# A change to a kernel

A Trainium2 kernel in raw Bass. Each change is traced through the code before it is run; then its result is given, and at the end why.

## The inputs

From the reference program:

~~~python
kernel_name = 'mk_hybrid_d2_jaxref_r8_8c9f8e'
~~~

The reference program's inputs, by name, type and shape:

~~~text
L0_attn_a_x: float32 [1, 1024, 256]
L0_attn_a_Wq: float32 [16, 256, 16]
L0_attn_a_bq: float32 [16, 16]
L0_attn_a_Wk: float32 [16, 256, 16]
L0_attn_a_bk: float32 [16, 16]
L0_attn_a_Wv: float32 [16, 256, 16]
L0_attn_a_bv: float32 [16, 16]
L0_attn_a_Wo: float32 [256, 256]
L0_attn_a_bo: float32 [256]
L0_attn_b_wq: float32 [2048, 256]
L0_attn_b_bq: float32 [2048]
L0_attn_b_wk: float32 [2048, 256]
L0_attn_b_bk: float32 [2048]
L0_attn_b_wv: float32 [2048, 256]
L0_attn_b_bv: float32 [2048]
L0_attn_b_gq: float32 [2048]
L0_attn_b_gk: float32 [2048]
L0_attn_b_w_mix: float32 [1, 5]
L0_attn_b_wo: float32 [256, 2048]
L0_attn_b_bo: float32 [256]
L0_ffn_wg_router: float32 [32, 256]
L0_ffn_w_gate: float32 [32, 256, 176]
L0_ffn_w_up: float32 [32, 256, 176]
L0_ffn_w_down: float32 [32, 176, 256]
L0_ffn_ws_gate: float32 [256, 352]
L0_ffn_ws_up: float32 [256, 352]
L0_ffn_ws_down: float32 [352, 256]
L1_attn_a_w_qkv: float32 [256, 288]
L1_attn_a_b_qkv: float32 [288]
L1_attn_a_w_fc: float32 [256, 256]
L1_attn_a_b_fc: float32 [256]
L1_attn_b_Wqkv_w: float32 [4096, 256]
L1_attn_b_Wqkv_b: float32 [4096]
L1_attn_b_lambda_q1: float32 [128]
L1_attn_b_lambda_k1: float32 [128]
L1_attn_b_lambda_q2: float32 [128]
L1_attn_b_lambda_k2: float32 [128]
L1_attn_b_subln_w: float32 [256]
L1_attn_b_out_w: float32 [256, 2048]
L1_attn_b_out_b: float32 [256]
L1_ffn_ln1_w: float32 [256]
L1_ffn_ln2_w: float32 [256]
L1_ffn_kv_d_w: float32 [256, 64]
L1_ffn_q_d_w: float32 [256, 64]
L1_ffn_k_u_w: float32 [64, 128]
L1_ffn_v_u_w: float32 [64, 256]
L1_ffn_q_u_w: float32 [64, 128]
L1_ffn_rope_k_w: float32 [256, 128]
L1_ffn_rope_q_w: float32 [64, 128]
L1_ffn_o_w: float32 [256, 256]
L1_ffn_sh_gate: float32 [256, 128]
L1_ffn_sh_up: float32 [256, 128]
L1_ffn_sh_down: float32 [128, 256]
L1_ffn_r_gate: float32 [7, 256, 128]
L1_ffn_r_up: float32 [7, 256, 128]
L1_ffn_r_down: float32 [7, 128, 256]
L1_ffn_router_w: float32 [256, 7]
L1_ffn_router_b: float32 [7]
~~~

## The kernel

This version passes the check below. Parts that the changes do not touch are left out, as marked.

~~~python
from contextlib import ExitStack
import math
import numpy as np
import concourse.bass as bass
from concourse import mybir
F32 = mybir.dt.float32
BF16 = mybir.dt.bfloat16
U32 = mybir.dt.uint32
I32 = mybir.dt.int32
ALU = mybir.AluOpType
ACT = mybir.ActivationFunctionType
X_AXIS = mybir.AxisListType.X
P = 128
T = 1024
NT = T // P
D = 256
C = D // P
H = 16
# ... lines 19 to 25 stand in the diff
ROWS_M = ROWS + 3
E0, F0, K0 = 32, 176, 6
FH = F0 // 2
CAP = 2 * (T * K0 // E0)
CT = CAP // P
SLOTS = E0 * CAP
FS = 2 * F0
NS = FS // FH
DROPPED = 65536.0
# ... lines 35 to 47 left out
    def __init__(self, sem, base=0):
        self.sem, self.base = sem, base
    def at(self, n):
        return n + self.base
class Kernel:
# ... lines 53 to 60 left out
    def freed(self, name):
        if name not in self.counts:
            c = self.count(name)
            c.base = CREDIT
            self.credited.append(c)
# ... lines 66 to 79 left out
class Steps:
# ... lines 81 to 86 left out
    def wait(self, n=None):
        self.eng.wait_ge(self.count.sem, self.count.at(self.offset + (self.n if n is None else n)))
# ... lines 89 to 96 left out
def constants_stage(k):
    nc, d = k.nc, k.dram
    loaded, late = k.count("constants_loaded"), k.count("late_constants")
    with Stage(k) as st:
# ... lines 101 to 104 left out
        def _(sp):
# ... lines 106 to 108 left out
            sp.dma_start(k.iota[:], d["c_iota"]).then_inc(late.sem, 16)
            sp.dma_start(k.sel[:], d["c_sel"]).then_inc(late.sem, 16)
# ... lines 111 to 127 left out
def norm_stage(k, src, nat, rms_weight=None, layernorm=True, preload=None):
    nc = k.nc
    stats, spread, rows = k.count("norm_stats"), k.count("norm_spread"), k.count("norm_rows")
    turned, weight = k.count("norm_turned"), k.count("norm_weight")
    steps = k.count("dve_steps")
    rms = rms_weight is not None
    roots = 2 * int(layernorm) + int(rms)
    halves = [range(0, NT // 2), range(NT // 2, NT)]
    with Stage(k) as st:
        bn = k.bn
        mv = st.sb("mv", [P, NT, 2])
        base = st.sb("base", [P, 2, NT])
# ... lines 140 to 151 left out
        def _(dve):
            s = Steps(dve, steps)
            for half in halves:
                if not k.bn_made:
                    for i in half:
                        s.mark(nc.vector.bn_stats(bn[:, i, :], src[:, i, :]))
                    s.wait()
                for i in half:
                    s.mark(nc.vector.bn_aggr(mv[:, i, :], bn[:, i, :]))
                s.wait()
                if layernorm:
                    tiles = slice(half.start, half.stop)
                    nc.vector.tensor_scalar(base[:, 0, tiles], mv[:, tiles, 1], EPS, None, ALU.add).then_inc(stats.sem, 1)
            if layernorm:
                for i in range(NT):
                    if i % (NT // 2) == 0:
                        dve.wait_ge(spread.sem, spread.at(1 + i // (NT // 2)))
# ... lines 169 to 174 left out
            if rms:
# ... lines 176 to 182 left out
                dve.wait_ge(spread.sem, spread.at(roots))
# ... lines 184 to 187 left out
            for n in (1, 3):
                dve.wait_ge(turned.sem, turned.at(n + 1))
# ... lines 190 to 197 left out
        def _(act):
            if rms:
                act.wait_ge(weight.sem, weight.at(16))
            for n in (0, 2):
                act.wait_ge(turned.sem, turned.at(n + 1))
# ... lines 203 to 208 left out
        def _(pool):
            for n in range(roots):
                pool.wait_ge(stats.sem, stats.at(n + 1))
                if n:
                    pool.wait_ge(spread.sem, spread.at(n))
                g = 0 if n < 2 * int(layernorm) else 1
                tiles = slice(n * NT // 2, (n + 1) * NT // 2) if g == 0 else slice(0, NT)
                nc.gpsimd.tensor_tensor(scale[:, g, tiles], base[:, g, tiles], k.minus_half[:, tiles], ALU.pow).then_inc(spread.sem, 1)
        @block.tensor
        def _(pe):
            keep_busy(k, BUSY_NORM)
            for half in range(2):
                for c in range(C):
                    for j in range(4):
                        i = 4 * half + j
                        pe.wait_ge(rows.sem, rows.at(i + 1))
                        last = nc.tensor.transpose(k.ps[:, 2 * half + c, j * P:(j + 1) * P],
                                                   scaled[:, i, c * P:(c + 1) * P], k.ident[:])
                    last.then_inc(turned.sem, 1)
        stats.base += roots
        spread.base += roots
        rows.base += NT
        turned.base += 4
# ... lines 232 to 234 left out
def stack_runs(eng, out, parts, cols, done):
    row = 0
    for part in range(3):
        again = (3 - part) * HD
        eng.dma_start(out[row:row + again, cols], parts[0:3 - part].rearrange("j d h t -> (j d) (h t)")).then_inc(done.sem, 16)
        row += again
def stack_copies(eng, out, parts, cols, done):
    row = 0
    for part in range(3):
        for _ in range(3 - part):
            eng.dma_start(out[row:row + HD, cols], parts[part].rearrange("d h t -> d (h t)")).then_inc(done.sem, 16)
            row += HD
def stack_pair(k, kind, sp, pair, qs, ks, stacked):
    cols, heads = bass.ds(pair * (2 * T), 2 * T), bass.ds(pair * 2, 2)
    if kind == "mqa":
        stack_runs(sp, qs, stack_of(k, "q", heads), cols, stacked)
    else:
        stack_copies(sp, qs, stack_of(k, "q", heads), cols, stacked)
        stack_runs(sp, ks, stack_of(k, "k", heads), cols, stacked)
def stacked_per_pair(kind):
    return 16 * (3 if kind == "mqa" else 6 + 3)
class SmallWeights:
    def __init__(self, k, kind, st):
# ... lines 258 to 266 left out
        else:
            self.w_in = st.sb("w_in", [P, C, 3 * D if kind == "mha" else D + 2 * HD])
            self.b_qk = st.sb("b_qk", [P, 4])
            self.b_v = st.sb("b_v", [P, D if kind == "mha" else HD])
# ... lines 271 to 281 left out
def small_projections(k, kind, weights, qf, kf, v, qs, ks):
    nc, d = k.nc, k.dram
    loaded, made, evac = k.count("small_weights"), k.count("small_products"), k.count("small_copied")
    rooms, swapped, turned = k.count("small_turned"), k.count("rotary_swapped"), k.count("rotary_turned")
    by_act, by_dve = k.count("operand_by_act"), k.count("operand_by_dve")
    first, second, third, rest = (k.count(n) for n in ("part_0", "part_1", "part_2", "part_rest"))
    stored, stacked, shared_stacked = k.count("parts_stored"), k.count("parts_stacked"), k.count("shared_stacked")
    late_stored = k.count("late_parts_stored")
    k_rows = HD if kind == "mqa" else P
# ... lines 291 to 296 left out
    scale = HD ** -0.5
    with Stage(k) as st:
        if kind == "mla":
# ... lines 300 to 302 left out
            turn = st.sb("turn", [P, 2, T])
# ... lines 304 to 331 left out
        def store_part(eng, n, j):
            side, c, _, _ = units[n]
            rows = rows_of(side)
            size = HD // 2 if kind == "mla" else HD
# ... lines 336 to 339 left out
            eng.dma_start(d[side + "_parts"][j, dim:dim + size, head:head + heads, :].rearrange("d h t -> h d t"),
                          parts[side][j][:, c, :]).then_inc((stored if n < EARLY else late_stored).sem, 16)
        @block.sync
        def _(sp):
# ... lines 344 to 346 left out
            sp.wait_ge(stored.sem, stored.at(48 * EARLY))
            if kind == "mqa":
                stack_copies(sp, ks, stack_of(k, "k", bass.ds(0, 1)), slice(0, T), shared_stacked)
# ... lines 350 to 352 left out
        if kind == "mla":
# ... lines 354 to 381 left out
            def _(act):
# ... lines 383 to 399 left out
                for n in range(2):
                    act.wait_ge(made.sem, made.at(9 + n))
                    nc.scalar.copy(v[:, 4 * n:4 * n + 4, :, 0:HD],
                                   k.ps_flat[:, 2 * n * BANK:2 * n * BANK + T].rearrange("p (i h d) -> p i h d", i=4, d=HD))
            @block.vector
            def _(dve):
                def swap(nth, m, bank):
                    dve.wait_ge(made.sem, made.at(nth))
                    nc.vector.tensor_tensor(turn[:, m, :], k.ps_flat[:, bank * BANK:bank * BANK + T], sin[:], ALU.mult)\
                        .then_inc(swapped.sem, 1)
                def add(m, dst):
                    dve.wait_ge(swapped.sem, swapped.at(m + 1))
                    dve.wait_ge(turned.sem, turned.at(m + 1))
                    nc.vector.tensor_tensor(dst[:, 1, :], dst[:, 1, :], turn[:, m, :], ALU.add).then_inc(by_dve.sem, 1)
                nc.vector.memset(v[:, :, :, HD:HD + 1], 1.0)
# ... lines 415 to 428 left out
            def _(pool):
                pool.wait_ge(loaded.sem, loaded.at(16 * n_loads))
                for m, dst in ((0, kf), (1, qf)):
                    pool.wait_ge(evac.sem, evac.at(3 + 3 * m))
                    nc.gpsimd.tensor_tensor(dst[:, 1, :], raw[:, m, :], cos[:], ALU.mult).then_inc(turned.sem, 1)
                pool.wait_ge(turned.sem, turned.at(2))
# ... lines 435 to 438 left out
            turned.base += 2
        else:
            v_cols = D if kind == "mha" else HD
            @block.tensor
            def _(pe):
# ... lines 444 to 453 left out
                v_at = 2 * D if kind == "mha" else D + HD
# ... lines 455 to 464 left out
            def _(dve):
                nc.vector.memset(v[:, :, :, HD:HD + 1], 1.0)
# ... lines 467 to 481 left out
                for n in range(4):
                    dve.wait_ge(rooms.sem, rooms.at(n + 1))
                    for i in range(2):
                        bank = ps[:, n, i * D:i * D + v_cols].rearrange("p (h d) -> p h d", d=HD)
                        nc.vector.tensor_tensor(v[:, 2 * n + i, :, 0:HD], bank, b_v[:].rearrange("p (h d) -> p h d", d=HD), ALU.add)
# ... lines 487 to 512 left out
        stored.base += 48 * EARLY
        late_stored.base += 48 * (U - EARLY)
        shared_stacked.base += 96 * int(kind == "mqa")
def small_attention_stage(k, kind, qs, ks, v, ot, wo, bo, target):
# ... lines 517 to 520 left out
    turned, parts_made, moved = k.count("max_turned"), k.count("max_parts"), k.count("max_moved")
    st_ready, e_ready, masked = k.count("scores_ready"), k.count("exps_ready"), k.count("exps_masked")
    used, copied = k.freed("value_products"), k.freed("head_copied")
    stored = [k.freed(f"head_stored_{u}") for u in range(2)]
    steps, early, zeros = k.count("dve_steps"), k.count("out_early"), k.count("zeros_made")
    ones_made, inv, spread, projected = k.count("sums_cleared"), k.count("out_inverse"), k.count("out_spread"), k.count("out_product")
    pairs, ring, e_ring, ahead = H // 2, 3, 4, 2
    block_at = lambda c, j: (c, j, max(c * BANK, j * P), (c + 1) * BANK - max(c * BANK, j * P))
    plans = [[block_at(0, j) for j in range(4)] + [block_at(1, j) for j in (0, 1, 2, 3, 4, 5, 6, 7)]]
    plans += [[block_at(1, j) for j in (0, 1, 2, 5, 6, 7, 3, 4)] + [block_at(0, j) for j in range(4)]] * (pairs - 1)
    U = len(plans[0])
    tracks = [[(pair, n) for pair in range(x, pairs, 2) for n in range(U)] for x in range(2)]
# ... lines 533 to 537 left out
    N = len(stream)
# ... lines 539 to 541 left out
    for pair, plan in enumerate(plans):
# ... lines 543 to 547 left out
    nth_copy = {h: n for n, h in enumerate(copies)}
    copied_before = {}
    for x in range(2):
        own = [h for h in copies if h[0] % 2 == x]
        copied_before.update({h: nth_copy[own[n - 1]] + 1 for n, h in enumerate(own) if n})
# ... lines 553 to 555 left out
    M = len(tiles)
    rounds = [(0, 0, NT // 2), (0, NT // 2, NT)] + [(pair, 0, NT) for pair in range(1, pairs)]
    R = len(rounds)
    pieces, starts, ends = [], {}, {}
    for r, (pair, first, stop) in enumerate(rounds):
        starts[len(pieces)] = r
        pieces += [(pair, u, *tile) for u in range(2) for tile in tiles if first <= tile[0] < stop]
        ends[len(pieces) - 1] = r
    lead = [sum(p[4] for p in pieces[:n]) for n in range(len(pieces) + 1)]
# ... lines 565 to 607 stand in the diff
            uses[what, m] = use
            use += 1
    USES = use
    with Stage(k) as st:
        zero = st.sb("zero", [P, SLOTS * D // P // ZERO_DMAS]) if kind == "mha" else None
        e = st.sb("e", [P, e_ring, 2, BANK])
        ob = st.sb("ob", [P, 2, BANK])
        raw = st.sb("raw", [P, 2, 2, NT, 2])
        mx = st.sb("mx", [P, 2 * NT])
        neg = st.sb("neg", [2 * NT, P])
        mask = st.sb("mask", [P, BANK])
        sums, inverse = st.sb("sums", [P, P]), st.sb("inverse", [P, P])
# ... lines 620 to 623 left out
        nth_product = {m: n + 1 for n, m in enumerate(m for what, m in order if what == "project")}
        early_loads = 16 if bo is None else 32
# ... lines 626 to 637 left out
        def _(pe):
            def piece(m):
                pair, u, i, col, w = pieces[m]
                if m in starts:
                    pe.wait_ge(stacked.sem, stacked.at(pair * per_pair + per_pair))
                at = (MAX_BANK + uses["piece", m] % ring) * BANK
                pe.wait_ge(freed.sem, freed.at(uses["piece", m] + 1 - ring))
# ... lines 645 to 648 left out
            def turn_maxima(r):
                rows = 2 * (rounds[r][2] - rounds[r][1])
                at = (MAX_BANK + uses["turn", r] % ring) * BANK
                pe.wait_ge(reduced.sem, reduced.at(r + 1))
                pe.wait_ge(freed.sem, freed.at(uses["turn", r] + 1 - ring))
                nc.tensor.transpose(ps[0:rows, at:at + P], mx[:, 0:rows], k.ident[:])\
                    .then_inc(turned.sem, 1)
            def scores(g, u):
                pair, n = stream[g]
                c, j, t0, w = plans[pair][n]
                if u == 0 and g >= ahead:
                    pe.wait_ge(e_ready.sem, e_ready.at(g + 1 - ahead))
                if u == 0 and (n == 0 or (pair, j, c) == (0, 0, 1)):
                    pe.wait_ge(moved.sem, moved.at(pieces_moved((pair + 1 if pair else c) + 1)))
                h, base = 2 * pair + u, (2 * (g % ahead) + u) * BANK
# ... lines 664 to 667 left out
            def values(items):
                for g in items:
# ... lines 670 to 673 left out
                    if g in half_starts and half_starts[g] in copied_before:
                        pe.wait_ge(copied.sem, copied.at(copied_before[half_starts[g]]))
                for g in items:
# ... lines 677 to 679 left out
                    for u in range(2):
                        row = pair % 2 * HALF + u * VROWS
                        last = nc.tensor.matmul(ps[row:row + HD + 1, col:col + w], v[:, j, 0 if shared_k else 2 * pair + u, :],
                                                e[:, g % e_ring, u, 0:w], start=g in half_starts, stop=g in half_ends)
                    last.then_inc(used.sem, 1)
            def spread_inverse(c, n):
                at = (MAX_BANK + uses["spread", (c, n)] % ring) * BANK
                rows = slice(c * HALF, (c + 1) * HALF)
                pe.wait_ge(k.count("late_constants").sem, 32)
                pe.wait_ge(inv.sem, inv.at({(0, 0): 1, (0, 1): 1, (1, 1): 2, (1, 0): 3}[c, n]))
                pe.wait_ge(freed.sem, freed.at(uses["spread", (c, n)] + 1 - ring))
                for q in range(4):
                    last = nc.tensor.matmul(ps[:, at + q * P:at + (q + 1) * P], k.sel[rows, 4 * n + q, c, :], inverse[rows, :],
                                            start=True, stop=True)
                last.then_inc(spread.sem, 1)
            def project(n, chunks):
                at = (MAX_BANK + uses["project", (n, chunks)] % ring) * BANK
                pe.wait_ge(early.sem, early.at(early_loads))
                pe.wait_ge(freed.sem, freed.at(uses["project", (n, chunks)] + 1 - ring))
                pe.wait_ge(freed.sem, freed.at(uses["spread", (chunks[-1], n // 2)] + 1))
                for i in (2 * n, 2 * n + 1):
                    for c in chunks:
                        last = nc.tensor.matmul(ps[:, at + i % 2 * D:at + (i % 2 + 1) * D], ot[:, c, i * P:(i + 1) * P], wo[:, c, :],
# ... lines 703 to 706 left out
            for what, m in order:
                if what == "piece":
                    piece(m)
                elif what == "turn":
                    turn_maxima(m)
                elif what == "scores":
                    scores(*m)
                elif what == "values":
                    values(m)
                elif what == "spread":
                    spread_inverse(*m)
                elif what == "project":
                    project(*m)
# ... lines 720 to 726 stand in the diff
            if kind == "mha":
                act.wait_ge(zeros.sem, 1)
            for g in range(N + ahead):
                if kind == "mha" and g % U == 0 and g < N:
                    rows = d["expert_out"].rearrange("(p a) n -> p (a n)", p=P)
                    width = SLOTS * D // P // ZERO_DMAS
                    for n in range(g // U * (ZERO_DMAS // pairs), (g // U + 1) * (ZERO_DMAS // pairs)):
                        act.dma_start(rows[:, n * width:(n + 1) * width], zero[:]).then_inc(k.count("slots_zeroed").sem, 16)
                if g < N:
# ... lines 736 to 738 left out
                    bank = 2 * (g % ahead)
                    nc.scalar.activation(e[:, g % e_ring, :, 0:w], k.ps[:, bank:bank + 2, 0:w], ACT.Exp).then_inc(e_ready.sem, 1)
                if g % ahead:
                    for before in (g - ahead - 1, g - ahead):
# ... lines 743 to 747 left out
        def _(dve):
            s = Steps(dve, steps)
            def piece(m):
                pair, u, i, col, w = pieces[m]
                at = (MAX_BANK + uses["piece", m] % ring) * BANK
                dve.wait_ge(ready.sem, ready.at(m + 1))
                best, bank = raw[:, pair % 2, u, i, col // BANK:col // BANK + 1], ps[:, at:at + w]
                if col + w == (i + 1) * P:
                    nc.vector.tensor_tensor_reduce(bank, bank, mask[:, BANK - w:BANK], 1.0, -3.0e38, ALU.add, ALU.max, best).then_inc(freed.sem, 1)
                else:
# ... lines 758 to 763 stand in the diff
                        .then_inc(reduced.sem, 1)
            def negate(r):
                rows, at = 2 * (rounds[r][2] - rounds[r][1]), (MAX_BANK + uses["turn", r] % ring) * BANK
                dve.wait_ge(turned.sem, turned.at(r + 1))
                if r:
                    dve.wait_ge(moved.sem, moved.at(pieces_moved(r)))
                found = ps[0:rows, at:at + P]
                nc.vector.tensor_scalar(parts[0][0:rows, :], found, -1.0, None, ALU.mult).then_inc(parts_made.sem, 1)
                dve.wait_ge(parts_made.sem, parts_made.at(r * 3 + 1))
                nc.vector.scalar_tensor_tensor(neg[0:rows, :], found, -1.0, parts[0][0:rows, :], ALU.mult, ALU.subtract).then_inc(freed.sem, 1)
                dve.wait_ge(freed.sem, freed.at(uses["turn", r] + 1))
                nc.vector.tensor_copy(parts[1][0:rows, :], neg[0:rows, :]).then_inc(parts_made.sem, 1)
                dve.wait_ge(parts_made.sem, parts_made.at(r * 3 + 2))
                nc.vector.tensor_tensor(parts[2][0:rows, :], neg[0:rows, :], parts[1][0:rows, :], ALU.subtract)\
# ... lines 778 to 785 stand in the diff
            def normalise(c, n):
                at = (MAX_BANK + uses["spread", (c, n)] % ring) * BANK
                dve.wait_ge(spread.sem, spread.at(nth_spread[c, n]))
                cols = ot[:, c, n * BANK:(n + 1) * BANK]
                nc.vector.tensor_tensor(cols, cols, ps[:, at:at + BANK], ALU.mult).then_inc(freed.sem, 1)
            def add_product(n, chunks):
                at = (MAX_BANK + uses["project", (n, chunks)] % ring) * BANK
                dve.wait_ge(projected.sem, projected.at(nth_product[n, chunks]))
                if bo is not None:
                    s.wait()
                if n < 2 and chunks == (1,):
                    dve.wait_ge(freed.sem, freed.at(uses["project", (n, (0,))] + 1))
                two = target[:, 2 * n:2 * n + 2, :].rearrange("p i n -> p (i n)")
                nc.vector.tensor_tensor(two, two, ps[:, at:at + BANK], ALU.add).then_inc(freed.sem, 1)
            def statistics(n):
                dve.wait_ge(freed.sem, freed.at(uses["project", (n, (0, 1) if n >= 2 else (1,))] + 1))
                for i in (2 * n, 2 * n + 1):
                    nc.vector.bn_stats(k.bn[:, i, :], target[:, i, :])
            nc.vector.memset(sums[:], 1.0).then_inc(ones_made.sem, 1)
# ... lines 805 to 808 left out
            for what, m in order:
                if what == "piece":
                    piece(m)
                elif what == "turn":
                    negate(m)
                elif what == "inverse":
                    inverse_of(m)
                elif what == "spread":
                    normalise(*m)
                elif what == "bias" and bo is not None:
                    dve.wait_ge(early.sem, early.at(early_loads))
                    s.mark(nc.vector.tensor_tensor(target[:], target[:], bc(bo[:].unsqueeze(1), [P, NT, D]), ALU.add))
                elif what == "project":
# ... lines 822 to 827 left out
        def _(sp):
            def move_maxima(r):
                pair, first, stop = rounds[r]
                count = stop - first
                for j in range(3):
                    sp.wait_ge(parts_made.sem, parts_made.at(r * 3 + j + 1))
                    row = qs[ROWS + j:ROWS + j + 1, :]
                    if count == NT:
                        sp.dma_start(row[:, 2 * pair * T:(2 * pair + 2) * T].rearrange("a (r t) -> a r t", t=P), parts[j][0:2 * NT, :]).then_inc(moved.sem, 16)
                    else:
                        for u in range(2):
# ... lines 839 to 876 stand in the diff
        early.base += early_loads
        ones_made.base += 1
        inv.base += 3
        spread.base += 4
        projected.base += len(nth_product)
        stacked.base += per_pair * pairs
        ready.base += len(pieces)
        freed.base += USES
        for n in (reduced, turned):
            n.base += R
        parts_made.base += 3 * R
        moved.base += pieces_moved(R)
        for n in (st_ready, e_ready, used):
# ... lines 890 to 897 stand in the diff
        qs = st.sb("qs", [ROWS_M, H * T], BF16)
        ks = st.sb("ks", [ROWS_M, (1 if shared_k else H) * T], BF16)
        v = st.sb("v", [P, NT, 1 if shared_k else H, HD + 1])
        with Stage(k) as inner:
            weights = SmallWeights(k, kind, inner)
            norm_stage(k, k.x, k.xn, k.dram["ln1"] if kind == "mla" else None, preload=weights.load)
            qf = inner.sb("qf", [P, C, T])
            kf = inner.sb("kf", [P, C, T])
            small_projections(k, kind, weights, qf, kf, v, qs, ks)
        ot = st.sb("ot", [P, C, T])
        wo = st.sb("wo", [P, C, D])
        bo = None if kind == "mla" else st.sb("bo", [P, D])
        small_attention_stage(k, kind, qs, ks, v, ot, wo, bo, k.xn if kind == "mla" else k.x)
# ... lines 911 to 940 left out
def route_stage(k, layer, wr, w_in, w_out, ex):
# ... lines 942 to 944 left out
    chosen, places, stored = k.count("router_chosen"), k.count("router_places"), k.count("token_rows_stored")
    share_ready, tiles_found, lanes_found, scaled = (k.count(n) for n in ("token_shares", "slot_tiles", "slot_lanes", "slot_tiles_scaled"))
    listed, rows_ready = k.count("slots_listed"), k.count("slot_rows_ready")
    made, silu, up, hidden = k.count("shared_products"), k.count("shared_silu"), k.count("shared_up"), k.count("shared_hidden")
# ... lines 949 to 952 left out
    N, TILES = NT * K0, E0 * CT
    units = [(m, n) for m in range(NS) for n in range(2)]
    EARLY, MIDDLE = 3, 5
    with Stage(k) as st:
# ... lines 957 to 973 left out
        def _(sp):
            sp.dma_start(table[:, :, 0:D], k.xn[:]).then_inc(stored.sem, 16)
# ... lines 976 to 979 left out
            sp.dma_start(slot_rows(k)[0:1, :], null_row[:]).then_inc(stored.sem, 16)
            sp.wait_ge(share_ready.sem, share_ready.at(1))
            sp.dma_start(table[:, :, D:XW], dense[:]).then_inc(stored.sem, 16)
        @block.gpsimd
        def _(pool):
# ... lines 985 to 1001 left out
            pool.wait_ge(stored.sem, stored.at(48))
# ... lines 1003 to 1047 left out
        def _(act):
# ... lines 1049 to 1055 left out
            def scale(i):
# ... lines 1057 to 1059 left out
                rows = slice(i * K0, (i + 1) * K0)
# ... lines 1061 to 1071 left out
        def _(dve):
# ... lines 1073 to 1115 left out
            for half in range(2):
                rows = slice(half * N // 2, (half + 1) * N // 2)
# ... lines 1118 to 1142 left out
        stored.base += 48
# ... lines 1144 to 1148 left out
def experts_stage(k, layer, ex):
# ... lines 1150 to 1152 left out
    turned, rows_t, made = k.count("expert_turned"), k.count("expert_rows"), k.count("expert_products")
    silu, hidden, hidden_turned = k.count("expert_silu"), k.count("expert_hidden"), k.count("expert_hidden_turned")
    hidden_t, down = k.count("expert_hidden_copied"), k.count("expert_down")
    copied, placed = k.count("expert_copied"), k.count("expert_rows_placed")
# ... lines 1157 to 1160 left out
    with Stage(k) as st:
# ... lines 1162 to 1170 left out
        def _(sp):
            def load_choice(r, half=0, first=0, stop=NT):
# ... lines 1173 to 1175 left out
                sp.wait_ge(fetched[(r + half) % 3].sem, fetched[(r + half) % 3].at(16 * ((r + half) // 3)))
                row = (layer * K0 + r) * T
                sp.dma_start(choices[:, r, first:stop, :], d["expert_out"][row + first * P:row + stop * P, :].rearrange("(i p) n -> p i n", p=P))\
                    .then_inc(fetched[(r + half) % 3].sem, 16)
# ... lines 1180 to 1191 left out
        def _(pool):
            for e in range(1, AHEAD):
                ex.fetch_rows(nc.gpsimd, e)
            for e in range(E0):
                u = e % OUT_BUFFERS
                pool.wait_ge(placed.sem, placed.at(e + 1))
                for nth, s in enumerate(OUT_ORDER):
                    n = e * CT + s
                    pool.wait_ge(copied.sem, copied.at(e * CT + nth + 1))
# ... lines 1201 to 1206 left out
        def _(pe):
            def turn_rows(e):
# ... lines 1209 to 1216 left out
                last.then_inc(turned.sem, 1)
            def turn_hidden(e):
                pe.wait_ge(hidden.sem, hidden.at(e + 1))
                if e:
                    pe.wait_ge(hidden_t.sem, hidden_t.at(e))
                    pe.wait_ge(copied.sem, copied.at((e - 1) * CT + 1))
# ... lines 1223 to 1239 left out
            def project(e):
# ... lines 1241 to 1243 left out
                if e:
                    pe.wait_ge(copied.sem, copied.at(e * CT))
# ... lines 1246 to 1251 left out
            for e in range(E0 + 1):
# ... lines 1253 to 1258 left out
                if e:
                    project(e - 1)
        @block.vector
        def _(dve):
            def copy_rows(e):
                dve.wait_ge(turned.sem, turned.at(e + 1))
# ... lines 1265 to 1277 left out
            def add_choice(r, half=0, first=0, stop=NT):
                dve.wait_ge(fetched[(r + half) % 3].sem, fetched[(r + half) % 3].at(16 * ((r + half) // 3 + 1)))
# ... lines 1280 to 1298 left out
            for half in range(2):
                first, stop = half * NT // 2, (half + 1) * NT // 2
                add_choice(K0 - 1, half, first, stop)
# ... lines 1302 to 1306 left out
        def _(act):
# ... lines 1308 to 1312 left out
            def output(e):
# ... lines 1314 to 1316 left out
                for s in OUT_ORDER:
                    nc.scalar.activation(y[:, u, s, :], ps[:, DOWN + s * D:DOWN + (s + 1) * D], ACT.Copy,
                                         scale=rows[:, e % BUFFERS, s, share:share + 1]).then_inc(copied.sem, 1)
# ... lines 1320 to 1327 left out
        copied.base += E0 * CT
        for n in (turned, rows_t, made, silu, hidden, hidden_turned, hidden_t, down, placed):
# ... lines 1330 to 1351 left out
    made, silu, hidden = k.count("dense_products"), k.count("dense_silu"), k.freed("dense_hidden")
# ... lines 1353 to 1484 left out
def shifted_project_stage(k, w, load_head, qg, kg, mix, rk, rq):
# ... lines 1486 to 1488 left out
    made, squared, scaled = k.freed("qk_products"), k.freed("qk_squared"), k.freed("qk_scaled")
    summed = k.freed("qk_summed")
    totals, based, inverse, spread = (k.count(n) for n in ("qk_totals", "qk_based", "qk_inverse", "qk_spread"))
    steps = k.count("dve_steps")
    with Stage(k) as st:
        bg = st.sb("bg", [P, 2, 2, H])
        bgain = st.sb("bgain", [P, 2, H])
        sq = st.sb("sq", [P, 2, T])
        acc = st.sb("acc", [P, 2, T])
        base = st.sb("base", [P, 2 * NT])
# ... lines 1499 to 1505 left out
        def _(sp):
# ... lines 1507 to 1509 left out
            with sp.Fori(0, H // 2 - 1) as it:
# ... lines 1511 to 1514 left out
        def _(pe):
            with pe.Fori(0, H // 2) as it:
# ... lines 1517 to 1526 left out
            pe.wait_ge(summed.sem, summed.at(2 * H))
# ... lines 1528 to 1532 left out
            pe.wait_ge(inverse.sem, inverse.at(2))
# ... lines 1534 to 1536 left out
            last.then_inc(spread.sem, 1)
        @block.scalar
        def _(act):
            act.wait_ge(params.sem, params.at(48))
            with act.Fori(0, H // 2) as it:
# ... lines 1542 to 1550 left out
        def _(pool):
            pool.wait_ge(based.sem, based.at(1))
            nc.gpsimd.tensor_tensor(inv[:], base[:], k.minus_half[:], ALU.pow).then_inc(inverse.sem, 1)
        @block.vector
        def _(dve):
# ... lines 1556 to 1562 left out
            with dve.Fori(0, H // 2) as it:
# ... lines 1564 to 1576 left out
            nc.vector.tensor_scalar(base[:], ps[:, 0:2 * NT], 1.0 / (H * D2), EPS_SHIFTED, ALU.mult, ALU.add)\
                .then_inc(based.sem, 1)
            dve.wait_ge(inverse.sem, inverse.at(1))
            nc.vector.tensor_scalar(rq[:], inv[:, 0:NT], D2 ** -0.5, None, ALU.mult)
            nc.vector.tensor_copy(wide[:], bc(inv[:, NT:2 * NT].unsqueeze(2), [P, NT, P])).then_inc(inverse.sem, 1)
            dve.wait_ge(spread.sem, spread.at(1))
# ... lines 1583 to 1585 left out
        for u in range(2):
            loaded[u].base += 8 * H
        for n in (made, squared, scaled):
            n.base += 2 * H
        summed.base += 2 * H
        for n in (totals, based, spread):
            n.base += 1
        inverse.base += 2
def shifted_attention_stage(k, qg, kg, mix, rk, rq):
# ... lines 1595 to 1597 left out
    made, taken, added = k.count("head_chunks"), k.count("head_chunks_copied"), k.freed("band_added")
    scored, shifted, exped, probs = (k.count(n) for n in ("band_scored", "band_shift", "band_exps", "band_probs"))
    turned, turned_copied = k.count("band_turned"), k.freed("band_turned_copied")
    summed, copied = k.freed("band_summed"), k.freed("band_copied")
    steps = k.count("dve_steps")
    W = PAD_L + T + PAD_R
    N = H * NT
# ... lines 1605 to 1609 left out
    for h in range(H + 1):
        for i in range(NT):
            what = ("mix", h + 1, i) if i < 2 else ("values", h + 1, i - 2) if i < 4 else ("project", h - 1, i - 4)
            if (i < 4 and h + 1 < H) or (i >= 4 and h >= 1):
                in_step[h * NT + i] = what
                chunks.append(what)
    index = {what: n for n, what in enumerate(chunks)}
    def nth(kind, n):
        return sum((c[0] == "project") == (kind == "project") for c in chunks[:n + 1])
    with Stage(k) as st:
        wv = st.sb("wv", [P, 2, C * P])
        wo = st.sb("wo", [P, 2, D])
        bv = st.sb("bv", [P, H])
# ... lines 1623 to 1630 left out
        ot = k.xn[:].rearrange("p i n -> p (i n)").rearrange("p (u t) -> p u t", u=2)
        block = st.block()
        @block.sync
        def _(sp):
# ... lines 1635 to 1638 left out
            def load_output(h):
                if h >= 2:
                    sp.wait_ge(made.sem, made.at(index["project", h - 2, 3] + 1))
# ... lines 1642 to 1648 left out
            for h in range(2, H):
# ... lines 1650 to 1652 left out
        def _(pe):
            def chunk(what):
                kind, h, j = what
                n = index[what]
                if n >= CHUNKS:
                    before = chunks[n - CHUNKS][0]
                    free = added if before == "project" else taken
# ... lines 1660 to 1670 left out
                else:
                    if j == 0:
                        pe.wait_ge(o_loaded[h % 2].sem, o_loaded[h % 2].at(16 * (h // 2 + 1)))
                    pe.wait_ge(copied.sem, copied.at(h * NT + 2 * j + 2))
                    for i in (2 * j, 2 * j + 1):
                        last = nc.tensor.matmul(k.ps[:, bank, (i % 2) * D:(i % 2 + 1) * D], ot[:, h % 2, i * P:(i + 1) * P],
# ... lines 1677 to 1688 left out
            def turn(n):
                pe.wait_ge(probs.sem, probs.at(n + 1))
                pe.wait_ge(copied.sem, copied.at(n + 1 - TURNS))
                for b in range(3):
                    last = nc.tensor.transpose(k.ps[:, TURN + n % TURNS, b * P:(b + 1) * P], pr[:, n % 4, b * P:(b + 1) * P], k.ident[:])
                last.then_inc(turned.sem, 1)
# ... lines 1695 to 1706 left out
            for s in range(N + NT):
                if s < N:
                    score(s)
                if 2 <= s < N + 2:
                    turn(s - 2)
# ... lines 1712 to 1716 left out
        def _(act):
# ... lines 1718 to 1725 left out
            for s in range(N + 2):
                if s < N:
                    act.wait_ge(shifted.sem, shifted.at(s + 1))
                    if s >= 4:
                        act.wait_ge(turned.sem, turned.at(s + 1 - 4))
# ... lines 1731 to 1733 left out
                if s >= 2:
                    m = s - 2
                    act.wait_ge(turned.sem, turned.at(m + 1))
                    act.wait_ge(summed.sem, summed.at(m + 1 - 2))
                    nc.scalar.copy(pt[:, m % 2, :], k.ps[:, TURN + m % TURNS, 0:3 * P]).then_inc(turned_copied.sem, 1)
                if s in in_step and in_step[s][0] != "project":
                    copy_chunk(in_step[s])
        @block.vector
        def _(dve):
# ... lines 1743 to 1756 left out
            for s in range(N + NT):
# ... lines 1758 to 1771 left out
                if 4 <= s < N + 4:
# ... lines 1773 to 1775 left out
                    if i == 0 and h >= 2:
                        dve.wait_ge(made.sem, made.at(index["project", h - 2, 3] + 1))
                    nc.vector.tensor_scalar(ot[:, h % 2, i * P:(i + 1) * P], k.ps[:, TURN + n % TURNS, 3 * P:BANK], bv[:, h:h + 1],
                                            None, ALU.add).then_inc(copied.sem, 1)
                if s in in_step and in_step[s][0] == "project":
# ... lines 1781 to 1784 left out
                    dve.wait_ge(added.sem, added.at(nth("project", n) - 4))
                    nc.vector.tensor_tensor(pair, pair, k.ps[:, CHUNK + n % CHUNKS, :], ALU.add).then_inc(added.sem, 1)
                if s % NT == 4 and s // NT + 1 < H:
# ... lines 1788 to 1790 left out
        for u in range(2):
            v_loaded[u].base += 8 * H
            o_loaded[u].base += 8 * H
        keys_ready.base += H
        made.base += len(chunks)
        taken.base += 4 * H
        added.base += 4 * H
        for n in (scored, shifted, exped, probs, turned, turned_copied, summed, copied):
            n.base += N
def layer_shifted(k):
    with Stage(k) as st:
        qg, kg = st.sb("qg", [P, H * T]), st.sb("kg", [P, H * T])
# ... lines 1803 to 1813 left out
def differential_stage(k, w, bv, load_group):
# ... lines 1815 to 1817 left out
    made, by_act, by_dve = k.freed("diff_made"), k.freed("diff_copied_act"), k.freed("diff_copied_dve")
    scored, shifted, exped, probs = (k.count(n) for n in ("diff_scored", "diff_shift", "diff_exps", "diff_probs"))
    turned, turned_copied = k.count("diff_turned"), k.freed("diff_turned_copied")
# ... lines 1821 to 1825 left out
    N = 2 * NT
# ... lines 1827 to 1833 left out
    with Stage(k) as st:
# ... lines 1835 to 1868 left out
        def _(pe):
            for it in range(G):
# ... lines 1871 to 1900 left out
                def turn(n):
# ... lines 1902 to 1909 left out
                    last.then_inc(turned.sem, 1)
# ... lines 1911 to 1926 left out
                def project(i):
# ... lines 1928 to 1941 left out
                for n in range(1, N):
# ... lines 1943 to 1945 left out
                    turn(n - 1)
                value(N - 2)
                pe.wait_ge(exped.sem, exped.at((it + 1) * (2 * N)))
                project(0)
                turn(N - 1)
                project(1)
                value(N - 1)
                project(2)
                value(N)
                project(3)
                value(N + 1)
                project(4)
                value(N + 2)
                for i in range(5, NT):
                    project(i)
        @block.scalar
        def _(act):
# ... lines 1963 to 1965 left out
            for it in range(G):
# ... lines 1967 to 1971 left out
                for n in range(R + 2):
                    i = n % NT
                    if n < N:
                        for m in range(2):
                            act.wait_ge(shifted.sem, shifted.at(it * (2 * N) + 2 * n + m + 1))
                            if m == 0 and n >= 2:
                                act.wait_ge(turned.sem, turned.at(it * N + n - 1))
# ... lines 1979 to 1998 left out
                    if 1 <= n <= N:
                        m = n - 1
                        width = (m % NT + 1) * P
                        act.wait_ge(turned.sem, turned.at(it * N + m + 1))
# ... lines 2003 to 2006 left out
        def _(dve):
# ... lines 2008 to 2021 left out
            for it in range(G):
# ... lines 2023 to 2029 left out
                def copy_values(half):
                    tiles = slice(half * NT // 2, (half + 1) * NT // 2)
                    dve.wait_ge(made.sem, made.at(it * (Q + 2) + Q + 1 + half))
                    bank = (4 + 2 * half) * BANK
# ... lines 2034 to 2058 left out
                assert s.n == DV, s.n
# ... lines 2060 to 2089 left out
        for n in (probs, turned, turned_copied, rows):
# ... lines 2091 to 2104 left out
def program(nc, dram, out, layers):
    with ExitStack() as ctx:
# ... lines 2107 to 2122 left out
        stored = k.count("output_stored")
        with Stage(k) as st:
            block = st.block()
            @block.sync
            def _(sp):
                sp.dma_start(out.rearrange("(i p) n -> p i n", p=P), k.x[:]).then_inc(stored.sem, 16)
                sp.wait_ge(stored.sem, 16)
# ... lines 2130 to 2140 left out
def constant_arrays():
# ... lines 2142 to 2148 left out
    iota = np.stack([np.broadcast_to(np.arange(E0), (P, E0)), np.broadcast_to(np.arange(E0) * CAP, (P, E0))], axis=1).astype(f)
    of_head = (np.arange(D)[None, :] // HD == np.arange(H)[:, None]).astype(f)
    sel = (np.eye(NT, dtype=f)[None, :, :, None] * of_head[:, None, None, :]).reshape(P, NT, C, P)
    rd = HD // 2
    perm = np.zeros((P, P), f)
    for h in range(H):
# ... lines 2155 to 2159 left out
    row = np.arange(P) % (rd // 2)
    roll = np.stack([np.roll(np.eye(P), s, axis=1) for s in ROLLS], axis=1).astype(f)
    return {"c_square": square, "c_band": band, "c_iota": np.ascontiguousarray(iota), "c_sel": sel, "c_perm": perm,
            "c_cos": np.cos(ang).T[row].astype(f), "c_sin": np.sin(ang).T[row].astype(f), "c_roll": roll}
def lay_out(a):
# ... lines 2165 to 2177 left out
    bk[0:HD, 0] = b[D:D + HD]
    o["mqa_bqk"] = np.concatenate([col(b[0:D]), bk], axis=1)
    o["mqa_bv"] = b[D + HD:].reshape(1, HD)
# ... lines 2181 to 2189 left out
def lay_out_more(g, o, cut, col):
    p = "L0_ffn_"
    o["moe_router"] = cut(g[p + "wg_router"].T)
    gu = np.stack([g[p + "w_gate"], g[p + "w_up"]], axis=1)
    o["expert_w_in"] = gu.reshape(E0, 2, C, P, F0).transpose(0, 3, 1, 2, 4).reshape(E0 * P, 2 * C * F0)
    o["expert_w_out"] = g[p + "w_down"].reshape(E0, 2, FH, D).transpose(0, 2, 1, 3).reshape(E0 * FH, 2 * D)
    gu = np.stack([g[p + "ws_gate"], g[p + "ws_up"]])
# ... lines 2197 to 2199 left out
    head = lambda w: w.reshape(H, D2, C, P).transpose(0, 3, 2, 1)
    o["shifted_w_qk"] = np.stack([head(g[p + "wq"]), head(g[p + "wk"])], axis=2).reshape(H * P, 2 * C * P)
    o["shifted_bg"] = np.stack([np.stack([col(g[p + b]), col(g[p + n])], axis=1) for b, n in (("bq", "gq"), ("bk", "gk"))], axis=1)
# ... lines 2203 to 2239 left out
~~~

## The check

Each version is built for the chip and then run in the instruction-level simulator with its race detector on. The run must end, and the outputs must be finite and agree with the reference within bounds. A version can fail by a data race, a semaphore race, a deadlock, NaN or inf, wrong values, a read of memory that it has not written, or a refusal by the build. The simulator fills memory that was never written with NaN and refuses most reads of bytes that still belong to an earlier tile. The race detector takes semaphore waits and drains, with what follows from them, as order. Queue order serves between TensorE's matmuls and transposes, except in the row-tile case below; on another engine it does not order a compute instruction's write after an earlier compute instruction's read, whatever the distance. It also counts as data races, when nothing orders them, two engines on one PSUM bank and 32-partition quadrant, reads included; two matmuls from different row tiles of one tiling mode into one bank and quadrant; and two Pool instructions in which different Q7 cores both read or both write the same 16 partitions, the cores being counted from each operand's start partition. A wait on an engine's compute instruction covers its earlier compute instructions. Most reads of SBUF or PSUM bytes last written under another tensor's name are refused, padding included.

## Change 1, to the kernel above

~~~diff
--- before.py
+++ after.py
@@ -19,7 +19,7 @@
 HD = 16
 BANK = 512
 MASKED = -1.0e30
-PIECES_AHEAD = 1.8
+PIECES_AHEAD, TURN_BEHIND = 1.95, 2
 VROWS, HALF = 32, 64
 PAIRS = [(0, 0), (0, 1), (0, 2), (1, 0), (1, 1), (2, 0)]
 ROWS = len(PAIRS) * HD
@@ -565,43 +565,38 @@
     per_turn = 2 * sum(w for _, _, _, w in plans[0])
     passed = [2 * sum(in_item(n)[3] for n in range(min(g, N))) for g in range(N + 2 * ahead + 1)]
     pieces_moved = lambda r: 48 * (r + min(r, 2))
-    order, n = [], 0
+    order, n, open_rounds = [], 0, []
     def quota(g, share):
         at = passed[g] + share * (passed[g + ahead] - passed[g])
         return min(per_turn + 4 * at, at + PIECES_AHEAD * per_turn)
     def emit_pieces(up_to):
         nonlocal n
-        made = []
         while n < len(pieces) and lead[n] < up_to:
             order.append(("piece", n))
-            made += [("turn", ends[n])] if n in ends else []
+            if n in ends:
+                open_rounds.append((n, ends[n]))
             n += 1
-        return made
-    first_round = lead[min(ends) + 1]
-    late = emit_pieces(first_round)
-    emit_pieces(lead[min(ends) + 1 + ring])
-    order += late
-    emit_pieces(first_round + 0.75 * (per_turn - first_round))
+            if open_rounds and n > open_rounds[0][0] + TURN_BEHIND:
+                order.append(("turn", open_rounds.pop(0)[1]))
+        if n == len(pieces) and open_rounds and lead[n] < up_to:
+            order.append(("turn", open_rounds.pop(0)[1]))
+    emit_pieces(0.8 * per_turn)
     order += [("scores", (g, u)) for g in range(ahead) for u in range(2)]
-    late = emit_pieces(per_turn)
+    emit_pieces(per_turn)
     outputs = {N - 18: [("inverse", 0), ("spread", (0, 0)), ("bias", 0)], N - 16: [("spread", (0, 1))],
                N - 14: [("project", (0, (0,)))], N - 12: [("project", (1, (0,)))],
-               N - ahead: [("inverse", 1), ("spread", (1, 1)), ("project", (2, (0, 1))), ("inverse", 2), ("project", (3, (0, 1))),
+               N - ahead: [("inverse", 1), ("spread", (1, 1)), ("inverse", 2), ("project", (2, (0, 1))), ("project", (3, (0, 1))),
                            ("spread", (1, 0)), ("stats", 2), ("stats", 3), ("project", (0, (1,))), ("project", (1, (1,))),
                            ("stats", 0), ("stats", 1)]}
     for g in range(0, N, ahead):
-        soon = []
         for a in range(2 * ahead):
             if g + ahead + a // 2 < N:
                 order.append(("scores", (g + ahead + a // 2, a % 2)))
-            if g == 0 and a == 3:
-                order += late
-                late = []
-            soon += emit_pieces(quota(g, 0.3 + 0.7 * (a + 1) / (2 * ahead)))
+            emit_pieces(quota(g, 0.3 + 0.7 * (a + 1) / (2 * ahead)))
         order.append(("values", (g, g + 1)))
-        order += late + soon + outputs.get(g, [])
-        late = emit_pieces(quota(g + ahead, 0.3))
-    assert n == len(pieces) and not late
+        order += outputs.get(g, [])
+        emit_pieces(quota(g + ahead, 0.3))
+    assert n == len(pieces) and not open_rounds
     use, uses = 0, {}
     for what, m in order:
         if what in ("piece", "turn", "spread", "project"):
@@ -720,7 +715,7 @@
         @block.scalar
         def _(act):
             def copy_half(pair, c):
-                act.wait_ge(stored[c].sem, stored[c].at(pair * 64))
+                act.wait_ge(stored[pair % 2].sem, stored[pair % 2].at(64 * (pair // 2)))
                 act.wait_ge(used.sem, used.at(half_of[pair, c][1] + 1))
                 rows = slice(pair % 2 * HALF, pair % 2 * HALF + VROWS + HD + 1)
                 nc.scalar.copy(ob[rows, c, :], ps[rows, OUT_BANK * BANK:(OUT_BANK + 1) * BANK]).then_inc(copied.sem, 1)
@@ -758,6 +753,7 @@
                     nc.vector.reduce_max(best, bank, X_AXIS).then_inc(freed.sem, 1)
                 if m in ends:
                     _, first, stop = rounds[ends[m]]
+                    dve.wait_ge(turned.sem, turned.at(ends[m]))
                     dve.wait_ge(freed.sem, freed.at(uses["piece", m] + 1))
                     found = raw[:, pair % 2, :, first:stop, :]
                     nc.vector.tensor_tensor(mx[:, 0:2 * (stop - first)].rearrange("p (u i) -> p u i", u=2), found[:, :, :, 0], found[:, :, :, 1], ALU.max)\
@@ -778,8 +774,8 @@
                     .then_inc(parts_made.sem, 1)
             def inverse_of(event):
                 first, stop = ((0, HALF), (HALF, P), (HALF, P))[event]
-                dve.wait_ge(stored[1].sem, stored[1].at(64 * (pairs // 2, pairs, pairs)[event]))
-                dve.wait_ge(stored[0].sem, stored[0].at(64 * (pairs // 2, pairs - 1, pairs)[event]))
+                dve.wait_ge(stored[0].sem, stored[0].at(64 * (pairs // 4, pairs // 2, pairs // 2)[event]))
+                dve.wait_ge(stored[1].sem, stored[1].at(64 * (pairs // 4, pairs // 2, pairs // 2 + 1)[event]))
                 if event == 2:
                     dve.wait_ge(spread.sem, spread.at(nth_spread[1, 1]))
                 nc.vector.reciprocal(inverse[first:stop, :], sums[first:stop, :]).then_inc(inv.sem, 1)
@@ -839,38 +835,37 @@
                             at = (2 * pair + u) * T + first * P
                             sp.dma_start(row[:, at:at + count * P].rearrange("a (r t) -> a r t", t=P), parts[j][u * count:(u + 1) * count, :])\
                                 .then_inc(moved.sem, 16)
-            def store(pair, c):
-                sp.wait_ge(copied.sem, copied.at(nth_copy[pair, c] + 1))
-                cols = slice(c * BANK, (c + 1) * BANK)
+            def store(pair, c=None):
+                sp.wait_ge(copied.sem, copied.at(nth_copy[pair, c or 0] + 1))
+                halves = slice(0, 2) if c is None else slice(c, c + 1)
                 for u in range(2):
                     row, h = pair % 2 * HALF + u * VROWS, 2 * pair + u
                     at = h % (H // C) * HD
-                    sp.dma_start(ot[at:at + HD, h // (H // C), cols], ob[row:row + HD, c, :]).then_inc(stored[c].sem, 16)
-                    sp.dma_start(sums[h * NT + 4 * c:h * NT + 4 * c + 4, :], ob[row + HD:row + HD + 1, c, :].rearrange("a (r t) -> a r t", t=P))\
-                        .then_inc(stored[c].sem, 16)
+                    cols = slice(halves.start * BANK, halves.stop * BANK)
+                    sp.dma_start(ot[at:at + HD, h // (H // C), cols], ob[row:row + HD, halves, :].rearrange("p c t -> p (c t)"))\
+                        .then_inc(stored[pair % 2].sem, 16)
+                    sp.dma_start(sums[h * NT + 4 * halves.start:h * NT + 4 * halves.stop, :],
+                                 ob[row + HD:row + HD + 1, halves, :].rearrange("a c (r t) -> a (c r) t", t=P)).then_inc(stored[pair % 2].sem, 16)
             def stack(pair):
                 if pair < pairs:
                     sp.wait_ge(stacked.sem, stacked.at(pair * per_pair))
                     stack_pair(k, kind, sp, pair, qs, ks, stacked)
             stack(1)
+            stack(2)
             for r in range(2):
                 move_maxima(r)
-            stack(2)
+            stack(3)
             sp.dma_start(wo[:], d[kind + "_wo"]).then_inc(early.sem, 16)
             if bo is not None:
                 sp.dma_start(bo[:], bc(d[kind + "_bo"], [P, D])).then_inc(early.sem, 16)
             sp.wait_ge(ones_made.sem, ones_made.at(1))
-            store(0, 0)
             move_maxima(2)
-            stack(3)
+            stack(4)
             for pair in range(pairs - 2):
-                if pair:
-                    store(pair, 1)
                 move_maxima(pair + 3)
-                stack(pair + 4)
-                store(pair, 0 if pair else 1)
-            store(pairs - 2, 1)
-            store(pairs - 2, 0)
+                store(pair)
+                stack(pair + 5)
+            store(pairs - 2)
             store(pairs - 1, 1)
             sp.wait_ge(inv.sem, inv.at(2))
             store(pairs - 1, 0)
@@ -890,8 +885,8 @@
             n.base += N
         masked.base += len(diagonals)
         copied.base += 2 * pairs
-        for c in range(2):
-            stored[c].base += 64 * pairs
+        stored[0].base += 64 * (pairs // 2)
+        stored[1].base += 64 * (pairs // 2 + 1)
 def small_attention(k, kind):
     with Stage(k) as st:
         shared_k = kind == "mqa"
~~~

### Trace

1. Hunks in order.
 - `PIECES_AHEAD` goes from 1.8 to 1.95 and `TURN_BEHIND` = 2 is new.
 - The `order` builder is rewritten: `open_rounds` places each "turn" after its round's last piece, and ("inverse", 2) moves ahead of project (2, (0, 1)).
 - `copy_half` waits on `stored[pair % 2]` instead of `stored[c]`.
 - The DVE `piece` gains a wait on `turned` before it writes `mx`.
 - `inverse_of` uses per-parity thresholds.
 - SP's `store` can move both halves of `ob` at once into `ot` and `sums`. The SP sequence of `stack`, `move_maxima` and `store` is reordered.
 - The final bases of `stored` change.

2. Sizes. `pairs` = 8, U = 12, N = 96 (8 * 12), `ahead` = 2. Plan 0 widths for c=0 are 512, 384, 256, 128, sum 1280. For c=1 they are 5*512+384+256+128 = 3328. `per_turn` = 2*4608 = 9216.

3. Does the turn builder lose or misplace a turn? Round 0 holds tiles 0 to 3, 10/36 of `per_turn`, so 0.28. `emit_pieces(0.8 * per_turn)` passes it, and its turn follows pieces end+1 and end+2. Round 1 ends at exactly `per_turn`, so its turn stays open through `emit_pieces(per_turn)`. Items 0 and 1, if they are pair 0's first two, add 2*(512+384) = 1792 to `passed`. The quota then reaches 9216+4*1792 by the end of g=0, so turn 1 enters before the scores of (0, 0, 1), plan item n=4. At the end `lead[n]` = 8*`per_turn`, and the quota exceeds it once `at` passes 6.05*`per_turn`. The second `if` then emits the last turn. The final assert has no evident reason to fire.

4. Is `mx` safe with turns delayed? Round r's write now follows `turned.at(ends[m])`, that is, transpose r-1 complete. That turn stands in `order` two pieces after its round's end, well before the next end. PE needs only `reduced.at(r)` and an old `freed` count for it. The wait is met and orders the PE read before the DVE write.

5. Credits for `stored`. A full store issues 2 heads * 2 DMAs * 16 = 64. Even pairs 0, 2, 4, 6 give 256 = 64*(8//2). Odd pairs 1, 3, 5 give 192, and pair 7 in two parts gives 128, total 320 = 64*(4+1). Both bases agree.
 Pair 2 waits for 64 (pair 0), and pair 7 waits for 192 (pairs 1, 3, 5). Can DMAs of two stores share a threshold? `store(pair+2)` waits on a copy that waited for the full earlier count, so no mixture arises. `store(7, 0)` follows `inv.at(2)`, which follows the DVE wait for 256 on `stored[1]`. These counts close.

6. The inverse events. Event 0 waits for 128 and 128, pairs 0 to 3, which are `sums` rows 0 to 63. Event 1 waits for 256 and 256, adding pairs 4, 5, 6 and half 1 of pair 7. Event 2 waits for 320, plus `spread` for (1, 1) before overwriting `inverse`. Project (2, (0, 1)) now sits behind event 2 on DVE. SP can finish `store(7, 0)` after `inv.at(2)` without it, so there is no cycle.

7. The shapes of the merged DMAs. `ob[row:row + HD, 0:2, :]` flattens to 16 x 1024 and matches `ot` columns 0:1024. The sums source is (1, 8, 128) against 8 rows of 128. The partition stays in dim 0 on the source, and later dims stay in its row. Both are legal.

8. Which copy does a merged store wait for? The line is `sp.wait_ge(copied.sem, copied.at(nth_copy[pair, c or 0] + 1))`. With c=None it names half 0. For pairs 1 to 7 the plan is half 1 (8 blocks), then half 0 (4 blocks), so half 0 is copied last and the wait covers both. Pair 0 differs: `plans = [[block_at(0, j) ...] + [block_at(1, j) ...]]` runs half 0 first. Its copy comes at plan item 3, while half 1 ends at item 11. So `store(0)` waits for the earlier copy and reads `ob[row:row + HD, 0:2, :]`, half 1 included. The old code had `store(0, 0)` and a later `store(0, 1)`, each on its own count.

9. Does something else order the half-1 copy before `store(0)`? SP runs `move_maxima(2)` and `move_maxima(3)` first. The latter waits for `parts_made` of round 3, which is pair 2, and so for PE's turn 3. Turn 3 needs pieces up to nearly 3*`per_turn`, which the quota allows when `at` reaches about 1.05*`per_turn`.
 PE knows of ACT's progress through `e_ready.at(g + 1 - ahead)` on scores. ACT makes the copy of item b in a later odd iteration, through `for before in (g - ahead - 1, g - ahead)`. The lines that build `stream` are left out, so two shapes are tried.

10. Pairs one after another: item 11 is copied in ACT iteration 13, after exp 13. Only `e_ready` 15 covers it, first awaited by scores 16. In the g=12 trip the scores issued are 14 and 15, whose wait is `e_ready` 13. There `at` = 9216 + share*2048 is already past the last pieces of pair 2, so turn 3 probably precedes scores 16 and gives no order.
 Two tracks interleaved, as `tracks` and `copied_before` by parity suggest: pair 0 ends later still, perhaps near g=17, and the gap widens. PE's `copied` wait for pair 2's first half also comes after pair 0's last values, too late to help turn 3.

11. Does ACT wait for SP instead? `copy_half(0, 1)` waits for `stored[0].at(0)`, which is already credited. The ACT write of `ob[rows, 1, :]` and the SP DMA read of the same bytes therefore have no order in either direction. The bytes are also fresh in this Stage, so NaN could travel into `ot`, but the unordered pair is the primary fault.

12. Can the new SP order deadlock? `store(1)` comes after `move_maxima(4)`, which serves pair 3. Pair 4 needs `move_maxima(5)`, after `store(1)` but before `store(2)`. `stack(5)` and `stack(6)` follow `store(0)` and `store(1)`, well before their pieces by the quota. No cycle shows.

13. Weighing. The counts, `mx`, the inverses and the shapes close. `store(0)` reads a half whose copy its wait does not name, and the only indirect path, through turn 3, appears too early in both stream shapes. The residual doubt is the unseen stream construction. The forecast is a data race on `ob` between ACT's copy of (0, 1) and SP's merged store, ahead of any NaN that follows from it.

Verdict before the run: it fails with a data race (chance of passing: 17 in 100).

### Result

The version read memory that it had not written, or went out of bounds.

~~~text
RuntimeError: Attempt to read data for sbuf tensor ob_6 (id: 48) accessed memory that's potentially conflicting with
  - q2_5 (line 77, 
~~~

## Trying a fix

Steps 8 and 11 found it. `ob_6` is the tensor that SP's merged `store(0)` reads; its half 1 still holds bytes under `q2_5`, since the wait names only `nth_copy[0, 0]`. Id 48 belongs to `ob_6`, line 77 to `q2_5`, where the text is cut.

~~~diff
--- before.py
+++ after.py
@@ -837,5 +837,5 @@
                                 .then_inc(moved.sem, 16)
             def store(pair, c=None):
-                sp.wait_ge(copied.sem, copied.at(nth_copy[pair, c or 0] + 1))
+                sp.wait_ge(copied.sem, copied.at(max(nth_copy[pair, half] for half in ((0, 1) if c is None else (c,))) + 1))
                 halves = slice(0, 2) if c is None else slice(c, c + 1)
                 for u in range(2):
~~~

The wait now names the later copy of whichever halves the store reads, so pair 0 waits for half 1 and the other pairs keep their counts. The new risk is a cycle: `store(0)` holds back `move_maxima(4)` and `stack(5)`, but pair 0's values need neither, since the scores of pair 3 and the pieces of pair 5 come later in `order`. A second fault in the unseen stream order or in the rewritten turns may have been hidden. Chance of passing: 77 in 100.

The patched version passed the check.

The run confirms that waiting for the later of the two copies removes the refusal, and that no second fault was hidden behind it, the feared cycle included; the patched version was not run on a chip. The patch cures the fault. It adds no more order than the merged read needs, and keeps the change whole. It gives up a start of `store(0)` before half 1 is copied, and the split stores of pair 7 keep their counts. The printed lines show no other place to mend.

## Why change 1 failed

The deciding rule is the check's own: most reads of bytes last written under another tensor's name are refused, this one included. Before the change each store moved one half and waited for that half's own copy, so the order of the halves within a pair did not matter.

A chip would be harmed if SP arrives early, as it did here (not run). The Trainium skill's page on DMA says that semaphore waits happen on the issuing sequencer and the DMA engines do none. Stale bytes would enter `ot` and `sums`, and no later store of pair 0 replaces them.

The trace in hindsight. Steps 8 to 10 reached the real cause. The wrong turn is step 11, repeated in step 13. It states "The bytes are also fresh in this Stage, so NaN could travel into `ot`" and ranks a race first.

Fresh was assumed. `ob` is allocated inside a new `Stage`, after the inner stage with `weights`, `qf` and `kf` has closed, so its space may have been used before under other names. The printed check says that most such reads are refused, and it lists a read of memory that the version has not written as a failure of its own.

Steps 9 and 10 had already argued that nothing is likely to hold SP back until the copy. Step 10 has one slip that changes nothing: `e_ready` 13 is the wait of scores 14 only, and scores 15 waits for 14, which still does not cover a copy made after exp 13. An early read meets the refusal at the read itself, before ACT's later write gives the race its second access. That pointed to the refusal rather than the race.

The sums of steps 2, 3, 5 and 6 hold on recount: 9216, 16384 behind the first quota, 256 and 320. The patched version's pass agrees with steps 4 to 7 and 12, which found no other fault.

To carry over. When per-half transfers are merged into one, check that the read is ordered after the last producer in every iteration, by its own wait or by another path, the first iteration with its different order included. If the read can come before the first write in a newly opened stage, expect a failure for a read of bytes last written under another name or never written, as well as a race.
